# A change to a kernel

A Trainium2 kernel in raw Bass. Each change is traced through the code before it is run; then its result is given, and at the end why.

## The inputs

The reference program's inputs, by name, type and shape:

~~~text
x: float32 [8, 256, 128]
ctx_1024: float32 [8, 256, 128]
g_xattn: float32 [4]
g_ffn: float32 [4]
L0_xattn_Wq: float32 [128, 128]
L0_xattn_bq: float32 [128]
L0_xattn_Wk: float32 [128, 128]
L0_xattn_bk: float32 [128]
L0_xattn_Wv: float32 [128, 128]
L0_xattn_bv: float32 [128]
L0_xattn_Wo: float32 [128, 128]
L0_xattn_bo: float32 [128]
L0_ffn_Wr: float32 [128, 8]
L0_ffn_br: float32 [8]
L0_ffn_W_up: float32 [4, 128, 341]
L0_ffn_b_up: float32 [4, 341]
L0_ffn_W_down: float32 [8, 341, 128]
L0_ffn_b_down: float32 [8, 128]
L1_xattn_ln_gamma: float32 [128]
L1_xattn_ln_beta: float32 [128]
L1_xattn_w_q: float32 [128, 1024]
L1_xattn_w_kv: float32 [128, 2048]
L1_xattn_w_out: float32 [1024, 128]
L1_xattn_b_out: float32 [128]
L1_xattn_gate: float32 [1]
L1_ffn_W_fc: float32 [512, 128]
L1_ffn_ln_w: float32 [512]
L1_ffn_ln_b: float32 [512]
L1_ffn_W_proj: float32 [128, 512]
L2_xattn_Wq: float32 [128, 128]
L2_xattn_Wk: float32 [128, 128]
L2_xattn_Wv: float32 [128, 128]
L2_xattn_Wp: float32 [128, 128]
L2_xattn_bp: float32 [128]
L2_ffn_W1: float32 [8, 128, 512]
L2_ffn_b1: float32 [8, 512]
L2_ffn_W2: float32 [8, 512, 128]
L2_ffn_b2: float32 [8, 128]
L2_ffn_Wr: float32 [128, 8]
L2_ffn_br: float32 [8]
L3_xattn_W_proj: float32 [128, 128]
L3_xattn_b_proj: float32 [128]
L3_ffn_router_w: float32 [128, 8]
L3_ffn_up_w: float32 [8, 128, 512]
L3_ffn_down_w: float32 [8, 512, 128]
~~~

## The kernel

This version passes the check below. Parts that the changes do not touch are left out, as marked.

~~~python
import numpy as np
import concourse.bass as bass
from concourse import mybir
from contextlib import ExitStack
F32 = mybir.dt.float32
F32R = mybir.dt.float32r
BF16 = mybir.dt.bfloat16
I32 = mybir.dt.int32
ALU = mybir.AluOpType
ACT = mybir.ActivationFunctionType
AX = mybir.AxisListType
P = 128
B, S, D = 8, 256, 128
TPB = S // P
NT = B * TPB
H = 16
DH = D // H
HU = H // 2
RING = 4
NEG = -1e30
LN_EPS = 1e-5
class Chip:
    def __init__(self, nc, ctx, arrays):
        self.nc, self.ctx, self.a = nc, ctx, arrays
        self.sublayer_sems = []
        sb = self.sb
        self.x = sb("x_res", [P, NT, D])
        self.xnT = sb("xnT", [P, NT, P])
        self.ident = sb("ident", [P, P])
        self.identb = sb("identb", [P, P], BF16)
        self.ones = sb("ones", [P, P])
        self.zrow = sb("zrow", [2, S])
        self.mhalf = sb("mhalf", [P, NT])
        self.gates_t = sb("gates_t", [P, 8])
        self.banks = [ctx.enter_context(nc.psum_tensor(f"bank{i}", [P, 512], F32)) for i in range(8)]
    def sb(self, name, shape, dt=F32):
        return self.ctx.enter_context(self.nc.sbuf_tensor(name, shape, dt))
    def sem(self, name):
        return self.ctx.enter_context(self.nc.semaphore(name))
# ... lines 40 to 52 left out
def need(eng, sem, value):
    if value > 0:
        eng.wait_ge(sem, value)
# ... lines 56 to 59 left out
def start_block(c, weights):
    nc, a = c.nc, c.a
    x_in, const, gate_in, gate_t = (c.sem(s) for s in ("x_loaded", "consts_ready", "gates_loaded", "gates_ready"))
    stats, rstd_ready, xn_ready, xT_ready, xnT_ready = (
        c.sem(s) for s in ("ln0_stats", "ln0_rstd", "ln0_xn", "ln0_xT", "ln0_xnT"))
    with ExitStack() as own:
        sb = lambda n, s: own.enter_context(nc.sbuf_tensor(n, s, F32))
# ... lines 67 to 69 left out
        ve = sb("ln0_ve", [P, NT])
        xn = sb("ln0_xn_t", [P, 2, 4, D])
        with nc.Block() as block:
            @block.sync
            def _(sp):
                sp.dma_start(c.x[:], a["x"]).then_inc(x_in, 16)
                sp.dma_start(c.gates_t[:, 0:4], a["g_xattn"].partition_broadcast(P)).then_inc(gate_in, 16)
                sp.dma_start(c.gates_t[:, 4:8], a["g_ffn"].partition_broadcast(P)).then_inc(gate_in, 16)
                for sem, dst, src in weights:
                    sp.dma_start(dst, src).then_inc(sem, 16)
            @block.gpsimd
            def _(g):
                g.memset(c.ones[:], 1.0).then_inc(const, 1)
# ... lines 83 to 85 left out
                g.affine_select(out=c.ident[:], in_=c.ones[:], compare_op=ALU.is_equal, fill=0.0, base=0,
# ... lines 87 to 90 left out
                g.tensor_scalar(ve[:], mv[:, :, 1], LN_EPS, None, ALU.add).then_inc(rstd_ready, 1)
                g.wait_ge(rstd_ready, 1)
                g.tensor_tensor(rstd[:], ve[:], c.mhalf[:], ALU.pow).then_inc(rstd_ready, 1)
# ... lines 94 to 123 left out
def attention(c, L, w, gate, window=0, rope=False):
    nc = c.nc
    W = P + window if window else S
    lo = [0, S - W]
    scale = float(1.0 / np.sqrt(DH))
    NPS, TPS, PA, PB, OPB, MISC = c.banks[0:2], c.banks[2:4], c.banks[4], c.banks[5], c.banks[6], c.banks[7]
    U = 2 * B
    pre = f"L{L}_"
    sem = lambda n: c.sublayer_sem(pre + n)
    (ct_in0, ct_in1, proj_q, proj_v, split_q, va_ready, stacked0, stacked1, n_ready, max_ready, shT_ready, sh_ready,
     shifted, t_ready, p_ready, pv_ready, o_ready, trT_ready, rc_ready, cn_ready, cnT_ready, cnT_copied,
     po_ready, resid, st_ready, mv_ready, rstd_ready, xn_ready, xT_ready, xnT_ready, zeroed, kf_ready, tmp_ready, tmp2) = (
        sem(n) for n in (
            "ctx_loaded0", "ctx_loaded1", "qk_projected", "v_projected", "qk_split", "v_ready", "stacked0",
            "stacked1", "scores_ready", "max_ready", "maxT_ready", "shift_ready", "shift_stacked",
            "scoresT_ready", "probs_ready", "pv_ready", "ctx_copied", "ctx_turned", "recip_ready", "ctx_normed",
            "ctxT_ready", "ctxT_copied", "out_ready", "resid_ready", "ln_stats", "ln_mv", "ln_rstd", "ln_xn",
            "ln_xT", "ln_xnT", "zeroed", "k_roped", "k_turned", "v_turned"))
    ct_in, stacked = [ct_in0, ct_in1], [stacked0, stacked1]
    with ExitStack() as own:
        sb = lambda n, s, d=F32: own.enter_context(nc.sbuf_tensor(pre + n, s, d))
        ct = sb("ct", [P, 2, S])
        parts = sb("parts", [P, 4, S], F32R)
        kf = sb("kf", [P, 3, S]) if rope else None
# ... lines 148 to 154 stand in the diff
        pt = sb("pt", [P, 4, TPB, S])
        os_ = sb("os", [P, 2, S])
        rc = sb("rc", [P, 2, TPB, 4])
        cn = sb("cn", [P, TPB, D])
        cnT = sb("cnT", [P, S])
        st = sb("st", [P, TPB, 6])
        mv = sb("mv", [P, TPB, 2])
        ve = sb("ve", [P, TPB])
        rstd = sb("rstd", [P, TPB])
        xn = sb("xn", [P, TPB, D])
        with nc.Block() as block:
            @block.sync
            def _(sp):
                def load_ctx(b):
                    if b >= 2:
                        sp.wait_ge(proj_v, b - 1)
                    sp.dma_start(ct[:, b % 2, :], c.a["ctxT"][:, b * S:(b + 1) * S]).then_inc(ct_in[b % 2], 16)
                def stack(u):
# ... lines 173 to 178 stand in the diff
                            sp.dma_start(dst[DH * term:DH * (term + 1), r, :, :].bitcast(F32), src).then_inc(stacked[u % 2], 16)
                    sp.dma_start(QS[24:26, r, :, :].bitcast(F32), c.zrow[:].unsqueeze(1).broadcast_to([2, HU, S])).then_inc(stacked[u % 2], 16)
                def shift(u):
                    sp.wait_ge(sh_ready, 2 * (u + 1))
                    sp.wait_ge(n_ready, (u + 1) * HU)
                    for k in range(2):
# ... lines 185 to 203 stand in the diff
                    xs = c.xnT[:, TPB * b:TPB * (b + 1), :].rearrange("p t n -> p (t n)")
                    need(pe, split_q, 4 * b)
                    if b >= 1:
                        pe.wait_ge(va_ready, b)
                    pe.wait_ge(ct_in[b % 2], 16 * (b // 2 + 1))
                    pe.matmul(PA[:, 0:S], w["WqT"], xs, start=True, stop=True)
                    m = pe.matmul(PA[:, S:2 * S], w["WkT"], ct[:, b % 2, :], start=True, stop=True)
                    if rope:
                        m = pe.matmul(PB[:, 0:S], w["WkTs"], ct[:, b % 2, :], start=True, stop=True)
                    m.then_inc(proj_q, 1)
                    if rope:
                        pe.wait_ge(tmp_ready, 2 * b + 2)
                    for t in range(TPB):
                        tok = ct[:, b % 2, t * P:(t + 1) * P]
                        m = pe.matmul(PB[:, t * D:(t + 1) * D], tok, w["WvT"], start=True, stop=True)
                        if rope:
                            m = pe.matmul(PB[:, (2 + t) * D:(3 + t) * D], tok, w["WvTs"], start=True, stop=True)
                    m.then_inc(proj_v, 1)
                def scores(u, h):
                    n, r = u * HU + h, u % RING
# ... lines 224 to 226 left out
                    for t in range(TPB):
                        o = NPS[n % 2][:, t * W:(t + 1) * W]
                        m = pe.matmul(o, QS[:, r, h, t * P:(t + 1) * P], KS[:, r, h, lo[t]:lo[t] + W],
# ... lines 230 to 233 left out
                def scores_t(u, h):
                    n, r = u * HU + h, u % RING
                    need(pe, p_ready, n - 1)
                    if h == 0:
                        pe.wait_ge(shifted, 32 * (u + 1))
                    for t in range(TPB):
                        o = TPS[n % 2][:, t * W:(t + 1) * W]
                        m = pe.matmul(o, KS[:, r, h, t * P:(t + 1) * P], QS[:, r, h, lo[t]:lo[t] + W],
                                      start=True, stop=not window)
                        if window:
                            m = pe.matmul(o, c.identb[:], w["mask"][:, t, :], start=False, stop=True)
                    m.then_inc(t_ready, 1)
                def pv(u, g):
                    G = 2 * u + g
                    pe.wait_ge(p_ready, 4 * (G + 1))
                    need(pe, o_ready, G)
                    pe.wait_ge(va_ready, u // 2 + 1)
                    for t in range(TPB):
                        for j in range(4):
                            n = 4 * G + j
                            h = n % H
                            m = pe.matmul(OPB[32 * j:32 * j + 32, lo[t]:lo[t] + W], va[:, u // 2 % 3, t, h, :],
                                          pt[:, n % 4, t, 0:W], start=(t == 0), stop=(t == 1),
                                          skip_group_check=bool(window))
                    m.then_inc(pv_ready, 1)
                def turn_max(u):
                    pe.wait_ge(max_ready, (u + 1) * HU)
                    need(pe, cn_ready, 2 * (u - 2) + 1)
                    for t in range(TPB):
                        m = pe.transpose(MISC[0:HU, t * P:(t + 1) * P], mx[:, u % 2, :, t], c.ident[:])
                    m.then_inc(shT_ready, 1)
                def turn_ctx(u, g):
                    G = 2 * u + g
                    pe.wait_ge(o_ready, G + 1)
                    need(pe, cn_ready, G)
                    for t in range(TPB):
                        m = pe.transpose(MISC[:, t * P:(t + 1) * P], os_[:, G % 2, t * P:(t + 1) * P], c.ident[:])
                    m.then_inc(trT_ready, 1)
                def turn_normed(b):
                    pe.wait_ge(cn_ready, 4 * (b + 1))
                    for t in range(TPB):
                        m = pe.transpose(MISC[:, t * P:(t + 1) * P], cn[:, t, :], c.ident[:])
                    m.then_inc(cnT_ready, 1)
                def out(b):
                    pe.wait_ge(cnT_copied, b + 1)
                    for t in range(TPB):
                        pe.matmul(MISC[:, t * D:(t + 1) * D], cnT[:, t * P:(t + 1) * P], w["WoT"],
                                  start=True, stop=False)
                        m = pe.matmul(MISC[:, t * D:(t + 1) * D], c.ones[0:1, :], w["bo"], start=False, stop=True)
                    m.then_inc(po_ready, 1)
                def turn_ln(b):
                    pe.wait_ge(xn_ready, 2 * (b + 1))
# ... lines 286 to 293 stand in the diff
                for t in range(U + 6):
                    N, T, T3 = t < U, 0 <= t - 2 < U, 0 <= t - 3 < U
                    b4, b5 = (t - 4) // 2, (t - 5) // 2
                    for h in range(HU):
                        if N:
                            scores(t, h)
                        if T:
                            scores_t(t - 2, h)
                        if h == 1:
                            if T3:
                                pv(t - 3, 1)
                            if 0 <= t - 1 < U:
                                turn_max(t - 1)
                        if h == 2 and t % 2 == 1 and 0 <= b5 < B:
                            need(pe, sh_ready, 2 * min(t, U))
                            turn_ln(b5)
                        if h == 3 and T3:
                            need(pe, sh_ready, 2 * min(t, U))
# ... lines 312 to 318 stand in the diff
                        if h == 5 and T:
                            pv(t - 2, 0)
                        if h == 6 and t % 2 == 0 and 0 <= b4 < B:
                            out(b4)
                        if h == 7 and T:
                            if t % 2 == 0 and b4 >= 0:
                                pe.wait_ge(resid, b4 + 1)
                            if t % 2 == 1:
                                need(pe, cn_ready, 2 * (t - 3) + 2)
                            need(pe, sh_ready, 2 * min(t, U))
                            turn_ctx(t - 2, 0)
            @block.scalar
            def _(act):
                def split(b):
                    act.wait_ge(proj_q, b + 1)
                    if b >= 1:
                        act.wait_ge(stacked[0], 16 * 7 * b)
                        act.wait_ge(stacked[1], 16 * 7 * b)
                    act.activation(parts[:, 0, :], PA[:, 0:S], ACT.Identity, bias=w["bq"]).then_inc(split_q, 1)
                    if rope:
                        act.wait_ge(kf_ready, b + 1)
                        act.copy(parts[:, 2, :], kf[:, 2, :]).then_inc(split_q, 1)
                    else:
                        act.activation(parts[:, 2, :], PA[:, S:2 * S], ACT.Identity, bias=w["bk"]).then_inc(split_q, 1)
                def exps(u, h):
                    n = u * HU + h
                    act.wait_ge(t_ready, n + 1)
                    need(act, pv_ready, n // 4)
                    src = TPS[n % 2][:, 0:TPB * W]
                    if window:
                        src = src.rearrange("p (t n) -> p t n", t=TPB)
                    else:
                        src = src.rearrange("p (t n) -> p t n", t=TPB)
                    act.activation(pt[:, n % 4, :, 0:W], src, ACT.Exp, scale=scale).then_inc(p_ready, 1)
                def copy_ctx(u, g):
                    G = 2 * u + g
                    act.wait_ge(pv_ready, G + 1)
                    need(act, trT_ready, G - 1)
                    act.copy(os_[:, G % 2, :], OPB[:, 0:S]).then_inc(o_ready, 1)
                def copy_normed(b):
                    act.wait_ge(cnT_ready, b + 1)
                    need(act, po_ready, b)
                    act.copy(cnT[:], MISC[:, 0:S]).then_inc(cnT_copied, 1)
                def copy_ln(b):
                    act.wait_ge(xT_ready, b + 1)
                    act.copy(c.xnT[:, TPB * b:TPB * (b + 1), :].rearrange("p t n -> p (t n)"),
                             MISC[:, 0:S]).then_inc(xnT_ready, 1)
                for s, all_loads in w["loaded"]:
                    act.wait_ge(s, all_loads)
                split(0)
                for t in range(U + 6):
                    T, T3 = 0 <= t - 2 < U, 0 <= t - 3 < U
                    b4, b5 = (t - 4) // 2, (t - 5) // 2
                    for h in range(HU):
                        if T:
                            exps(t - 2, h)
                        if h == 1 and T3:
# ... lines 376 to 392 stand in the diff
                    g.wait_ge(rstd_ready, 2 * b + 1)
                    g.tensor_tensor(rstd[:], ve[:], c.mhalf[:, 0:TPB], ALU.pow).then_inc(rstd_ready, 1)
            @block.vector
            def _(v):
                v3 = lambda ap: ap.rearrange("p (t h d) -> p t h d", t=TPB, h=H)
                def split(b):
                    v.wait_ge(proj_q, b + 1)
                    if rope:
                        v.wait_ge(split_q, 4 * b + 1)
                        v.tensor_tensor(kf[:, 0, :], PA[:, S:2 * S], w["cosT"], ALU.mult).then_inc(tmp_ready, 1)
                        v.tensor_tensor(kf[:, 1, :], PB[:, 0:S], w["sinT"], ALU.mult).then_inc(tmp_ready, 1)
                        v.wait_ge(tmp_ready, 2 * b + 2)
                        if b >= 1:
                            v.wait_ge(split_q, 4 * b)
                        v.tensor_tensor(kf[:, 2, :], kf[:, 0, :], kf[:, 1, :], ALU.add).then_inc(kf_ready, 1)
                    v.wait_ge(split_q, 4 * b + 2)
                    v.scalar_tensor_tensor(parts[:, 1, :], PA[:, 0:S], w["bq"], parts[:, 0, :].bitcast(F32),
                                           ALU.add, ALU.subtract).then_inc(split_q, 1)
                    if rope:
                        v.wait_ge(kf_ready, b + 1)
                        v.tensor_tensor(parts[:, 3, :], kf[:, 2, :], parts[:, 2, :].bitcast(F32),
                                        ALU.subtract).then_inc(split_q, 1)
                    else:
                        v.scalar_tensor_tensor(parts[:, 3, :], PA[:, S:2 * S], w["bk"],
# ... lines 417 to 423 stand in the diff
                        src = PB[:, :].rearrange("p (s t d) -> p s t d", s=2, t=TPB)
                        for s in range(2):
                            v.tensor_tensor(vt[:, s], src[:, s], w["cs"][:, s], ALU.mult).then_inc(tmp2, 1)
                        v.wait_ge(tmp2, 2 * b + 2)
                        x3 = lambda s: vt[:, s].rearrange("p t (h d) -> p t h d", h=H)
                        for t in range(TPB):
                            i = v.tensor_tensor(dst[:, t], x3(0)[:, t], x3(1)[:, t], ALU.add)
                        i.then_inc(va_ready, 1)
                    else:
                        for t in range(TPB):
                            if w["bv"] is None:
                                i = v.tensor_copy(dst[:, t], v3(PB[:, 0:S])[:, t])
                            else:
                                i = v.tensor_tensor(dst[:, t], v3(PB[:, 0:S])[:, t],
                                                    w["bv"].rearrange("p (h d) -> p h d", h=H), ALU.add)
                        i.then_inc(va_ready, 1)
                def maxima(u, h):
                    n = u * HU + h
# ... lines 442 to 444 left out
                    v.tensor_reduce(mx[:, u % 2, h, :], NPS[n % 2][:, 0:TPB * W].rearrange("p (t n) -> p t n", t=TPB),
                                    AX.X, ALU.max).then_inc(max_ready, 1)
                def shift(u):
                    v.wait_ge(shT_ready, u + 1)
                    need(v, shifted, 32 * (u - 1))
                    v.tensor_scalar(sh[:, u % 2, 0, :], MISC[0:HU, 0:S], -1.0, None, ALU.mult).then_inc(sh_ready, 1)
                    v.wait_ge(sh_ready, 2 * u + 1)
                    v.scalar_tensor_tensor(sh[:, u % 2, 1, :], MISC[0:HU, 0:S], -1.0,
# ... lines 453 to 467 left out
                                            ALU.mult)
                    i.then_inc(cn_ready, 1)
                def finish(b):
                    v.wait_ge(po_ready, b + 1)
                    xs = c.x[:, TPB * b:TPB * (b + 1), :].rearrange("p t n -> p (t n)")
                    v.scalar_tensor_tensor(xs, MISC[:, 0:S], gate, xs, ALU.mult, ALU.add).then_inc(resid, 1)
                    v.wait_ge(resid, b + 1)
                    for t in range(TPB):
                        v.bn_stats(st[:, t, :], c.x[:, TPB * b + t, :]).then_inc(st_ready, 1)
                    v.wait_ge(st_ready, 2 * (b + 1))
                    for t in range(TPB):
                        v.bn_aggr(mv[:, t, :], st[:, t, :]).then_inc(mv_ready, 1)
                def normalise(b):
                    v.wait_ge(mv_ready, 2 * (b + 1))
                    v.wait_ge(rstd_ready, 2 * (b + 1))
                    need(v, xT_ready, b)
# ... lines 484 to 493 stand in the diff
                    for h in range(HU):
                        if h == 0 and t % 2 == 1 and 0 <= b5 < B:
                            normalise(b5)
                        if h == 1 and 0 <= t - 1 < U:
                            shift(t - 1)
                        if N:
# ... lines 500 to 506 stand in the diff
                        if h == 7 and T:
                            norm_ctx(t - 2, 0)
def layer_norm_tail(c, own, pre, double=None):
    nc = c.nc
    sb = lambda n, s, d=F32: own.enter_context(nc.sbuf_tensor(pre + n, s, d))
    return dict(st=sb("st", [P, 4, 6]), mv=sb("mv", [P, 4, 2]), ve=sb("ve", [P, 4]), rstd=sb("rstd", [P, 4]),
                xn=sb("xn", [P, 4, D]))
def ffn(c, L, w, tgate, E, per_group, act_f, rule, double=None):
    nc = c.nc
    F = w["F"]
    FT = (F + P - 1) // P
    fm = [min(P, F - P * f) for f in range(FT)]
    CH = 4
    NC = NT // CH
    groups = E // per_group
    K = [(q, g) for q in range(NC) for g in range(groups)]
    UB, YB, GB, LB = c.banks[0:4], c.banks[4:6], c.banks[6], c.banks[7]
    pre = f"F{L}_"
    sem = lambda n: c.sublayer_sem(pre + n)
    (stepg2, xn1_ready) = (sem("gate_zeroed"), sem("ln_xn1"))
    (lg_ready, step, stepg, stepa, stepp, gates_ready, up_ready, h_ready, y_ready, added, gT_ready, gT_copied, bias_ready,
     bias_added, st_ready, mv_ready, rstd_ready, xn_ready, xT_ready, xnT_ready) = (sem(n) for n in (
# ... lines 529 to 531 left out
    with ExitStack() as own:
        sb = lambda n, s, d=F32: own.enter_context(nc.sbuf_tensor(pre + n, s, d))
# ... lines 534 to 543 left out
        st, mv, ve, rstd, xn = (ln[k] for k in ("st", "mv", "ve", "rstd", "xn"))
# ... lines 545 to 560 left out
        with nc.Block() as block:
# ... lines 562 to 632 left out
            def _(act):
# ... lines 634 to 636 left out
                act.activation(pr[:], pr[:], ACT.Exp).then_inc(stepa, 1)
# ... lines 638 to 650 left out
            def _(g):
# ... lines 652 to 655 left out
                for n in range(NC * rounds):
                    g.wait_ge(mv_ready, 4 * (n + 1))
                    g.tensor_scalar(ve[:], mv[:, :, 1], LN_EPS, None, ALU.add).then_inc(rstd_ready, 1)
                    g.wait_ge(rstd_ready, 2 * n + 1)
                    g.tensor_tensor(rstd[:], ve[:], c.mhalf[:, 0:4], ALU.pow).then_inc(rstd_ready, 1)
            @block.vector
            def _(v):
# ... lines 663 to 740 left out
                def stats(q, n, src):
                    for t in range(CH):
                        v.bn_stats(st[:, t, :], src(t)).then_inc(st_ready, 1)
# ... lines 744 to 746 left out
                def normalise(q, n, src):
# ... lines 748 to 750 left out
                    for t in range(CH):
                        v.tensor_scalar(xn[:, t, :], src(t), mv[:, t, 0:1], rstd[:, t:t + 1], ALU.subtract,
# ... lines 753 to 786 left out
def copy_ln(c, act, q, xT_ready, xnT_ready, bank, double):
    act.wait_ge(xT_ready, q + 1)
    dst = c.xnT[:, 4 * q:4 * (q + 1), :].rearrange("p t n -> p (t n)")
    if double:
        act.activation(dst, bank[:, :], ACT.Identity, bias=double[1], scale=double[0]).then_inc(xnT_ready, 1)
    else:
        act.copy(dst, bank[:, :]).then_inc(xnT_ready, 1)
def ternary_ffn(c, w, tgate):
# ... lines 795 to 801 left out
    sem = lambda n: c.sublayer_sem(pre + n)
    xh_all = sem("x_high")
    (prep, prep_pe, xs_ready, up_ready, g_ready, st_ready, mv_ready, rs_ready, hn_ready, hT_ready, hh_ready, hl_ready,
     y_ready, y_copied, yT_ready, added, st2_ready, mv2_ready, rs2_ready, xn_ready, xT_ready, xnT_ready) = (
        sem(n) for n in (
# ... lines 807 to 810 left out
    with ExitStack() as own:
        sb = lambda n, s, d=F32: own.enter_context(nc.sbuf_tensor(pre + n, s, d))
# ... lines 813 to 831 left out
        st, mv, ve, rstd, xn = (ln[k] for k in ("st", "mv", "ve", "rstd", "xn"))
        WF, WP = w["WfT"], w["WpT"].rearrange("p (j d) -> p j d", j=FT)
        with nc.Block() as block:
            @block.tensor
            def _(pe):
# ... lines 837 to 839 left out
                pe.matmul(LB[:, 0:2], c.ones[:], sums[:], start=True, stop=True).then_inc(prep_pe, 1)
# ... lines 841 to 893 left out
            def _(act):
# ... lines 895 to 897 left out
                for t in range(NT + 12):
# ... lines 899 to 902 left out
                    if 0 <= t - 2 < NT:
# ... lines 904 to 906 left out
                        for j in range(FT):
                            i = act.activation(hh[:, n // CH % 2, j, n % CH, :], HB[n % 2][:, j * P:(j + 1) * P],
                                               ACT.Copy, scale=w["lnw"][:, j:j + 1])
# ... lines 910 to 918 left out
            def _(g):
                a, b = 0, 0
                for t in range(NT + 12):
# ... lines 922 to 927 left out
                    if t - 7 >= 0 and (t - 7) % CH == CH - 1 and (t - 7) // CH < NC:
                        q = (t - 7) // CH
                        g.wait_ge(mv2_ready, CH * (q + 1))
                        g.tensor_scalar(ve[:], mv[:, :, 1], LN_EPS, None, ALU.add).then_inc(rs2_ready, 1)
                        g.wait_ge(rs2_ready, 2 * q + 1)
                        g.tensor_tensor(rstd[:], ve[:], c.mhalf[:, 0:4], ALU.pow).then_inc(rs2_ready, 1)
            @block.vector
            def _(v):
# ... lines 936 to 953 left out
                for j in range(FT):
                    i = v.tensor_scalar(lnb[:, j, :], c.ones[:], w["lnb"][:, j:j + 1], None, ALU.mult)
# ... lines 956 to 1007 left out
def wide_attention(c, w, gate):
# ... lines 1009 to 1011 left out
    M = B * NP
# ... lines 1013 to 1015 left out
    sem = lambda n: c.sublayer_sem(pre + n)
    (ct0, ct1, zeroed, gate_ready, qk_ready, hi_ready, lo_ready, n_ready, max_ready, p_ready, rc_ready, norm_ready,
     tr_ready, pt_ready, pv_ready, o_ready, vp_ready, v_ready, po_ready, resid, st_ready, mv_ready, rstd_ready,
     xn_ready, xT_ready, xnT_ready) = (sem(n) for n in (
         "ctx_loaded0", "ctx_loaded1", "zeroed", "gate_ready", "qk_projected", "split_high", "split_low",
         "scores_ready", "max_ready", "exp_ready", "recip_ready", "probs_normed", "probs_turned", "probsT_ready",
         "pv_ready", "ctx_copied", "v_projected", "v_ready", "out_ready", "resid_ready", "ln_stats", "ln_mv",
         "ln_rstd", "ln_xn", "ln_xT", "ln_xnT"))
    ct_in = [ct0, ct1]
    with ExitStack() as own:
        sb = lambda n, s, d=F32: own.enter_context(nc.sbuf_tensor(pre + n, s, d))
# ... lines 1027 to 1036 left out
        pt = sb("pt", [P, 4, TPB, S])
# ... lines 1038 to 1042 left out
        ve = sb("ve", [P, TPB])
        rstd = sb("rstd", [P, TPB])
        xn = sb("xn", [P, TPB, D])
        with nc.Block() as block:
            @block.sync
            def _(sp):
                for b in range(B):
                    if b >= 2:
                        sp.wait_ge(qk_ready, NP * (b - 1))
                        sp.wait_ge(vp_ready, 4 * (b - 1))
                    sp.dma_start(ct[:, b % 2, :], c.a["ctxT"][:, b * S:(b + 1) * S]).then_inc(ct_in[b % 2], 16)
            @block.tensor
            def _(pe):
                def project(m):
                    b, p = divmod(m, NP)
                    need(pe, lo_ready, 3 * m)
                    pe.wait_ge(ct_in[b % 2], 16 * (b // 2 + 1))
                    xs = c.xnT[:, TPB * b:TPB * (b + 1), :].rearrange("p t n -> p (t n)")
                    pe.matmul(QKB[:, 0:S], w["Wq"][:, p * P:(p + 1) * P], xs, start=True, stop=True)
                    pe.matmul(QKB[:, S:2 * S], w["Wk"][:, p * P:(p + 1) * P], ct[:, b % 2, :],
                              start=True, stop=True).then_inc(qk_ready, 1)
# ... lines 1064 to 1069 left out
                def scores(n):
# ... lines 1071 to 1073 left out
                    need(pe, p_ready, 2 * (n - 1))
# ... lines 1075 to 1090 left out
                def pv(m):
# ... lines 1092 to 1095 left out
                    for k in range(TPB):
                        for s in range(2):
                            h = 2 * p + s
                            i = pe.matmul(OB[W64 * s:W64 * (s + 1), 0:S], vv[:, b % 2, k, h * W64:(h + 1) * W64],
                                          pt[:, (2 * m + s) % 4, k, :], start=(k == 0), stop=(k == 1))
                    i.then_inc(pv_ready, 1)
                def out(b):
                    pe.wait_ge(o_ready, NP * (b + 1))
                    need(pe, xnT_ready, b)
                    for t in range(TPB):
# ... lines 1106 to 1109 left out
                        i = pe.matmul(o, c.ones[0:1, :], w["bo"], start=False, stop=True)
# ... lines 1111 to 1118 left out
                project(0)
                for m in range(M + 8):
                    b, p = divmod(m, NP)
                    for s in range(2):
# ... lines 1123 to 1128 left out
                        if s == 0 and m + 1 < M:
                            project(m + 1)
# ... lines 1131 to 1134 left out
                    if 3 <= p < 7 and b + 1 < B:
                        project_v(b + 1, p - 3)
                    if m >= 12 and (m - 12) % NP == 0 and (m - 12) // NP < B:
                        out((m - 12) // NP)
                    if m >= 15 and (m - 15) % NP == 0 and (m - 15) // NP < B:
                        turn_ln((m - 15) // NP)
            @block.scalar
            def _(act):
                def split(m):
                    act.wait_ge(qk_ready, m + 1)
                    need(act, n_ready, 2 * (m - 1))
                    for s in range(2):
                        r = slice(W64 * s, W64 * (s + 1))
                        act.activation(qh[r, m % 2, s, :], QKB[r, 0:S], ACT.Copy, scale=SC).then_inc(hi_ready, 1)
                    act.copy(kh[:, m % 2, :], QKB[:, S:2 * S]).then_inc(hi_ready, 1)
                def copy_v(b, i):
                    t, half = divmod(i, 2)
                    act.wait_ge(vp_ready, 4 * b + i + 1)
                    need(act, pv_ready, NP * (b - 1))
# ... lines 1154 to 1158 left out
                act.activation(g2[:], g2[:], ACT.Copy, scale=gate).then_inc(gate_ready, 1)
                act.wait_ge(zeroed, 2)
                split(0)
                for m in range(M + 8):
                    b, p = divmod(m, NP)
                    for s in range(2):
                        n = 2 * m + s
                        if m < M:
                            act.wait_ge(max_ready, n + 1)
                            need(act, tr_ready, n - 3)
                            for t in range(TPB):
                                act.activation(pn[:, n % 4, t, :], NPS[n % 2][:, t * S:(t + 1) * S], ACT.Exp,
                                               bias=nm[:, n % 4, t:t + 1],
                                               accum_out=sm[:, n % 4, t:t + 1]).then_inc(p_ready, 1)
# ... lines 1173 to 1175 left out
                        if s == 0 and m + 1 < M:
                            split(m + 1)
                        if s == 1 and 0 <= m - 3 < M:
                            k = m - 3
                            act.wait_ge(pv_ready, k + 1)
# ... lines 1181 to 1183 left out
                    if 3 <= p < 7 and b + 1 < B:
                        copy_v(b + 1, p - 3)
                    if m >= 15 and (m - 15) % NP == 0 and (m - 15) // NP < B:
# ... lines 1187 to 1191 left out
            def _(g):
                g.memset(ql[:].bitcast(F32), 0.0).then_inc(zeroed, 1)
                for m in range(M + 8):
# ... lines 1195 to 1201 left out
                    if m >= 13 and (m - 13) % NP == 0 and (m - 13) // NP < B:
                        k = (m - 13) // NP
                        g.wait_ge(mv_ready, 2 * (k + 1))
                        g.tensor_scalar(ve[:], mv[:, :, 1], LN_EPS, None, ALU.add).then_inc(rstd_ready, 1)
                        g.wait_ge(rstd_ready, 2 * k + 1)
                        g.tensor_tensor(rstd[:], ve[:], c.mhalf[:, 0:TPB], ALU.pow).then_inc(rstd_ready, 1)
            @block.vector
            def _(v):
                def split(m):
                    v.wait_ge(hi_ready, 3 * (m + 1))
                    for s in range(2):
                        r = slice(W64 * s, W64 * (s + 1))
                        v.scalar_tensor_tensor(ql[r, m % 2, s, :], QKB[r, 0:S], SC, qh[r, m % 2, s, :].bitcast(F32),
                                               ALU.mult, ALU.subtract).then_inc(lo_ready, 1)
                    v.tensor_tensor(kl[:, m % 2, :], QKB[:, S:2 * S], kh[:, m % 2, :].bitcast(F32),
                                    ALU.subtract).then_inc(lo_ready, 1)
                def recip(n):
                    v.wait_ge(p_ready, 2 * (n + 1))
                    v.reciprocal(rs[:, n % 4, :], sm[:, n % 4, :]).then_inc(rc_ready, 1)
                v.memset(qh[:].bitcast(F32), 0.0).then_inc(zeroed, 1)
                for s, all_loads in w["loaded"]:
                    v.wait_ge(s, all_loads)
                v.wait_ge(zeroed, 2)
                split(0)
                for m in range(M + 8):
                    for s in range(2):
# ... lines 1228 to 1234 left out
                        if 0 <= n - 4 < 2 * M:
                            k = n - 4
                            v.wait_ge(tr_ready, k + 1)
                            need(v, pv_ready, k // 2 - 1)
                            v.tensor_copy(pt[:, k % 4].rearrange("p t n -> p (t n)"), TRS[k % 2][:, :]).then_inc(pt_ready, 1)
                    if m + 1 < M:
                        split(m + 1)
                    if m >= 12 and (m - 12) % NP == 0 and (m - 12) // NP < B:
# ... lines 1243 to 1254 left out
                    if m >= 14 and (m - 14) % NP == 0 and (m - 14) // NP < B:
# ... lines 1256 to 1262 left out
def window_mask(c, name, window):
    W = P + window
    m = c.sb(name, [P, TPB, W], BF16)
    return m, window
def build_masks(c, masks):
    nc = c.nc
    made = c.sem("masks_made")
    with nc.Block() as block:
        @block.gpsimd
        def _(g):
            n = 0
            for m, window in masks:
# ... lines 1275 to 1277 left out
                W = P + window
                for t in range(TPB):
                    off = window * t
                    g.affine_select(out=m[:, t, :], in_=m[:, t, :], compare_op=ALU.is_ge, fill=NEG,
                                    base=off + window, pattern=[[-1, W]], channel_multiplier=1).then_inc(made, 1)
                    n += 1
                    g.wait_ge(made, n)
                    g.affine_select(out=m[:, t, :], in_=m[:, t, :], compare_op=ALU.is_ge, fill=NEG,
                                    base=window - off, pattern=[[1, W]], channel_multiplier=-1).then_inc(made, 1)
                    n += 1
                    g.wait_ge(made, n)
def program(nc, a, out, stages=range(8)):
    with ExitStack() as ctx:
        c = Chip(nc, ctx, a)
        stored = c.sem("stored")
        weights = []
        def load(name, shape, src, sems, place=None, after=None):
            t = c.sb("w_" + name, shape, F32)[:] if place is None else place
            if not sems:
                sems.append([c.sem("ld_" + name), 0])
            sems[0][1] += 16
            (weights if after is None else late[after]).append((sems[0][0], t, src))
# ... lines 1300 to 1303 left out
        W = {}
        if 0 in stages:
# ... lines 1306 to 1315 left out
            W[0] = w
        def cst(key, shape, l):
            return load(key, shape, a[key], l)
        if 1 in stages:
# ... lines 1320 to 1331 left out
            W[1] = w
        if 2 in stages:
            l = []
            W[2] = dict(Wq=load("L1Wq", None, a["L1_Wq"], l, middle[:, 0:1024]), Wk=load("L1Wk", None, a["L1_Wkv"][:, 0:1024], l, middle[:, 1024:2048]),
# ... lines 1336 to 1338 left out
        if 3 in stages:
            l = []
            W[3] = dict(WfT=load("F1Wf", None, a["F1_WfT"], l, middle[:, 4096:4608]), WpT=load("F1Wp", None, a["F1_WpT"], l, middle[:, 4608:5120]),
                        lnw=load("F1lnw", [P, 4], a["F1_lnw"], l), lnb=load("F1lnb", [P, 4], a["F1_lnb"], l), loaded=l)
        if 4 in stages:
# ... lines 1344 to 1351 left out
            W[4] = w
        if 6 in stages:
# ... lines 1354 to 1359 left out
            m = window_mask(c, "mask64b", 64) if 0 not in stages else (W[0]["mask"],)
# ... lines 1361 to 1364 left out
            W[6] = w
# ... lines 1366 to 1368 left out
        def load_late(stage):
            with nc.Block() as block:
                @block.sync
                def _(sp):
                    for s, t, src in late[stage]:
                        sp.dma_start(t, src).then_inc(s, 16)
        if 5 in stages:
# ... lines 1376 to 1384 left out
            W[5] = w
        if 7 in stages:
# ... lines 1387 to 1392 left out
            W[7] = w
        start_block(c, weights)
        build_masks(c, masks)
        if 0 in stages:
            attention(c, 0, W[0], c.gates_t[:, 0:1], window=64)
            c.end_sublayer()
        if 1 in stages:
            w = W[1]
# ... lines 1401 to 1403 left out
        if 2 in stages:
            wide_attention(c, W[2], c.gates_t[:, 1:2])
            c.end_sublayer()
        if 3 in stages:
            ternary_ffn(c, W[3], c.gates_t[:, 5:6])
            c.end_sublayer()
        load_late(3)
        if 4 in stages:
            attention(c, 2, W[4], c.gates_t[:, 2:3], rope=True)
            c.end_sublayer()
        if 5 in stages:
            ffn(c, 2, W[5], c.gates_t[:, 6:7], 8, 1, ACT.Gelu, "first")
            c.end_sublayer()
        if 6 in stages:
            attention(c, 3, W[6], c.gates_t[:, 3:4], window=64)
            c.end_sublayer()
        if 7 in stages:
            ffn(c, 3, W[7], c.gates_t[:, 7:8], 8, 1, ACT.Gelu_apprx_tanh, "four")
            c.end_sublayer()
        with nc.Block() as block:
            @block.sync
            def _(sp):
                sp.dma_start(out, c.x[:]).then_inc(stored, 16)
                sp.wait_ge(stored, 16)
def feature_first(w):
    return w.reshape(*w.shape[:-1], 2, HU, DH).swapaxes(-1, -2).reshape(w.shape)
def layout(i):
# ... lines 1431 to 1433 left out
    o["ctxT"] = i["ctx_1024"].reshape(B * S, D).T
# ... lines 1435 to 1461 left out
    turned = lambda w: np.stack([w[..., 1::2], w[..., 0::2]], -1).reshape(w.shape)
# ... lines 1463 to 1474 left out
    o["rope_cs"] = np.stack([cos, sin]).reshape(2, TPB, P, D).transpose(2, 0, 1, 3)
# ... lines 1476 to 1483 left out
    o["L1_ln"] = np.stack([i["L1_xattn_ln_gamma"], i["L1_xattn_ln_beta"]], 1)
    return {k: np.ascontiguousarray(v) for k, v in o.items()}
def kernel(**inputs):
# ... lines 1487 to 1495 left out
    return np.ascontiguousarray(y.transpose(1, 0, 2)).reshape(B, S, D)
~~~

## The check

Each version is built for the chip and then run in the instruction-level simulator with its race detector on. The run must end, and the outputs must be finite and agree with the reference within bounds. A version can fail by a data race, a semaphore race, a deadlock, NaN or inf, wrong values, a read of memory that it has not written, or a refusal by the build. The simulator fills memory that was never written with NaN and refuses most reads of bytes that still belong to an earlier tile.

## Change 1, to the kernel above

~~~diff
--- before.py
+++ after.py
@@ -148,7 +148,7 @@
         vt = sb("vt", [P, 2, TPB, D]) if rope else None
         QS = sb("q_stack", [P, RING, HU, S], F32R)
         KS = sb("k_stack", [P, RING, HU, S], F32R)
-        filled, ones_in = sem("stacks_cleared"), sem("stack_ones")
+        q_cleared, k_cleared = sem("q_stack_cleared"), sem("k_stack_cleared")
         va = sb("va", [P, 3, TPB, H, 32])
         mx = sb("mx", [P, 2, HU, TPB])
         sh = sb("sh", [HU, 2, 2, S], F32R)
@@ -173,6 +173,9 @@
                     b, hf, r = u // 2, u % 2, u % RING
                     sp.wait_ge(split_q, 4 * (b + 1))
                     need(sp, t_ready, (u - RING + 1) * HU)
+                    if u < RING:
+                        sp.wait_ge(q_cleared, u + 1)
+                        sp.wait_ge(k_cleared, u + 1)
                     for term, (qp, kp) in enumerate(((0, 2), (1, 2), (0, 3))):
                         for dst, part in ((QS, qp), (KS, kp)):
                             src = parts[hf * 64:hf * 64 + 64, part, :].bitcast(F32)
@@ -185,19 +188,15 @@
                         sp.dma_start(QS[24 + k:25 + k, u % RING, :, :].bitcast(F32), sh[:, u % 2, k, :].bitcast(F32)).then_inc(shifted, 16)
                 load_ctx(0)
                 load_ctx(1)
-                sp.wait_ge(filled, 2)
-                for r in range(RING):
-                    for k in range(2):
-                        sp.dma_start(KS[24 + k:25 + k, r, :, :].bitcast(F32), c.ones[0:HU * S // P, :]).then_inc(ones_in, 16)
                 stack(0)
                 stack(1)
                 for t in range(U + 2):
                     if t % 2 == 0 and t // 2 + 2 < B:
                         load_ctx(t // 2 + 2)
+                    if t >= 1 and t + 1 < U:
+                        stack(t + 1)
                     if t >= 1 and t - 1 < U:
                         shift(t - 1)
-                    if t >= 1 and t + 1 < U:
-                        stack(t + 1)
             @block.tensor
             def _(pe):
                 def project(b):
@@ -286,8 +285,6 @@
                     for t in range(TPB):
                         m = pe.transpose(MISC[:, t * P:(t + 1) * P], xn[:, t, :], c.ident[:])
                     m.then_inc(xT_ready, 1)
-                pe.wait_ge(zeroed, 2)
-                pe.wait_ge(ones_in, 16 * 2 * RING)
                 for s, all_loads in w["loaded"]:
                     pe.wait_ge(s, all_loads)
                 project(0)
@@ -312,7 +309,7 @@
                             if t % 2 == 1 and b5 >= 0:
                                 pe.wait_ge(xnT_ready, b5 + 1)
                             turn_ctx(t - 3, 1)
-                        if h == 3 and t % 2 == 0 and t // 2 + 1 < B:
+                        if h == 5 and t % 2 == 0 and t // 2 + 1 < B:
                             project(t // 2 + 1)
                         if h == 4 and t % 2 == 0 and 0 <= b4 < B:
                             turn_normed(b4)
@@ -376,17 +373,18 @@
                             copy_ctx(t - 3, 1)
                         if h == 2 and t % 2 == 1 and 0 <= b5 < B:
                             copy_ln(b5)
-                        if h == 3 and t % 2 == 0 and t // 2 + 1 < B:
-                            split(t // 2 + 1)
                         if h == 4 and t % 2 == 0 and 0 <= b4 < B:
                             copy_normed(b4)
+                        if h == 5 and t % 2 == 0 and t // 2 + 1 < B:
+                            split(t // 2 + 1)
                         if h == 5 and T:
                             copy_ctx(t - 2, 0)
             @block.gpsimd
             def _(g):
-                g.memset(QS[:].bitcast(F32), 0.0).then_inc(filled, 1)
+                g.memset(QS[:, 0].bitcast(F32), 0.0).then_inc(q_cleared, 1)
                 g.memset(va[:], 1.0).then_inc(zeroed, 1)
-                g.memset(ve[:], 0.0).then_inc(zeroed, 1)
+                for r in range(1, RING):
+                    g.memset(QS[:, r].bitcast(F32), 0.0).then_inc(q_cleared, 1)
                 for b in range(B):
                     g.wait_ge(mv_ready, 2 * (b + 1))
                     g.tensor_scalar(ve[:], mv[:, :, 1], LN_EPS, None, ALU.add).then_inc(rstd_ready, 1)
@@ -417,7 +415,7 @@
                                                parts[:, 2, :].bitcast(F32), ALU.add, ALU.subtract).then_inc(split_q, 1)
                     v.wait_ge(proj_v, b + 1)
                     if b == 0:
-                        v.wait_ge(zeroed, 2)
+                        v.wait_ge(zeroed, 1)
                     need(v, pv_ready, 4 * (b - 2))
                     dst = va[:, b % 3, :, :, 0:DH]
                     if rope:
@@ -484,10 +482,12 @@
                     for t in range(TPB):
                         v.tensor_scalar(xn[:, t, :], c.x[:, TPB * b + t, :], mv[:, t, 0:1], rstd[:, t:t + 1],
                                         ALU.subtract, ALU.mult).then_inc(xn_ready, 1)
-                v.memset(KS[:].bitcast(F32), 0.0).then_inc(filled, 1)
+                v.memset(KS[:, 0].bitcast(F32), 1.0).then_inc(k_cleared, 1)
                 for s, all_loads in w["loaded"]:
                     v.wait_ge(s, all_loads)
                 split(0)
+                for r in range(1, RING):
+                    v.memset(KS[:, r].bitcast(F32), 1.0).then_inc(k_cleared, 1)
                 for t in range(U + 6):
                     N, T, T3 = t < U, 0 <= t - 2 < U, 0 <= t - 3 < U
                     b4, b5 = (t - 4) // 2, (t - 5) // 2
@@ -500,7 +500,7 @@
                             maxima(t, h)
                         if h == 3 and T3:
                             norm_ctx(t - 3, 1)
-                        if h == 3 and t % 2 == 0 and t // 2 + 1 < B:
+                        if h == 5 and t % 2 == 0 and t // 2 + 1 < B:
                             split(t // 2 + 1)
                         if h == 6 and t % 2 == 0 and 0 <= b4 < B:
                             finish(b4)
~~~

### Trace

1. Hunks in order.
- h1: semaphores `filled` and `ones_in` become `q_cleared` and `k_cleared`.
- h2: for u < 4, `stack(u)` also waits for both at u+1.
- h3: the `filled` wait and the eight ones DMAs into KS rows 24 and 25 go. In the SP loop `stack(t + 1)` moves ahead of `shift(t - 1)`.
- h4: PE drops its `zeroed` and `ones_in` waits.
- h5: PE's `project` moves from h == 3 to h == 5.
- h6: ACT's `split` moves from h == 3 to h == 5. On GpSimd QS is cleared slot by slot, and the clear of `ve` is dropped.
- h7: Vector waits `zeroed` 1 instead of 2.
- h8: KS is set to 1.0 slot by slot, with slots 1 to 3 after `split(0)`.
- h9: Vector's `split` moves to h == 5.

2. h1 and h8, values. Stack DMAs write rows 8·term to 8·term+8 for three terms, so rows 0 to 23 of both QS and KS. QS rows 24 and 25 get zeros from `zrow` and later the shift. KS rows 24 and 25 keep 1.0, which is what the removed DMAs put there. Rows 26 to 127 hold 0 in QS and 1 in KS, so each product is 0. Does the 1.0 fill outside rows 24 and 25 disturb a score? It does not, because `g.memset(QS[:, 0].bitcast(F32), 0.0)` and, for slots 1 to 3, `g.memset(QS[:, r].bitcast(F32), 0.0)` together cover every slot. The Vector memset is a legal SBUF write, like the 0.0 one it replaces in form.

3. h2, clear before stack. `sp.wait_ge(q_cleared, u + 1)` for u = 0..3 needs 1, 2, 3, 4. GpSimd increments once for slot 0, then three times for slots 1 to 3. Each Q7 core takes the instructions in order and an instruction completes when all eight cores have finished, so count u+1 covers slot u. Vector gives 1 before `split(0)` and 2 to 4 after it, in a strict FIFO queue. For u ≥ 4 the slot was cleared by the stack of u-4. The stack DMAs write after these waits, and their completion raises `stacked`. Where PE waits for `stacked` is in left-out lines (224 to 226).

4. h8, can `stack(1)` starve? It needs `k_cleared` 2, which comes after Vector's `split(0)`. That split waits for `proj_q` 1, `split_q` 2, `proj_v` 1 and `zeroed` 1. PE's `project(0)` needs weights and `ct_in`, and in the rope case `tmp_ready` 2, produced by Vector's split itself after ACT's first `split_q`. ACT's `split(0)` waits for no stack (`if b >= 1`). None of these depends on `stack(1)`, so this startup completes.

5. h4, h6 and h7, dropped waits. PE reads `va` only in `pv`, after `pe.wait_ge(va_ready, u // 2 + 1)`. Vector raises that after `v.wait_ge(zeroed, 1)`, and the only increment of `zeroed` left is the memset of `va`. So PE is ordered through Vector. `ve` is wholly written by `g.tensor_scalar(ve[:], ...)` before `g.tensor_tensor(rstd[:], ve[:], ...)`, which waits `rstd_ready` 2·b+1. The clear was not needed for its contents.

6. h3, SP order. At t=1 `stack(2)` waits `split_q` 8, that is split(1), placed in trip 0. Then `shift(0)` waits `sh_ready` 2 and `n_ready` 8, and PE needs `shifted` 32 at trip 2. At t=3 `stack(4)` waits `split_q` 12, that is split(2) in trip 2, and `t_ready` 8, scores_t of unit 0 in trip 2. `shift(2)` behind it is first needed by `scores_t(2, 0)` in trip 4. For t=15 `stack` is skipped (t+1 = 16) and only `shift(14)` runs. The reorder is sound provided split(2) itself finishes in trip 2. That moves the question to the h == 5 placement.

7. h5, h6 and h9, trip t=0. T is false, so ACT issues no `exps`. PE reaches `project(1)` at h=5 with `split_q` 4 and `va_ready` 1. ACT reaches split(1) once `stacked[0]` and `stacked[1]` are 112. Vector follows after maxima(0, 5). The trip passes with or without rope.

8. Trip t=2, without rope (stages 0 and 6). PE at h=5 issues scores(2,5), scores_t(0,5), then `project(2)`, then `pv(0, 0)`, because the project line stands above `if h == 5 and T: pv(t - 2, 0)`. `project(2)` waits `split_q` 8, `va_ready` 2 and `ct_in`. These come from split(1), already done in trip 0, and from the load. No wait on split(2) exists here, so PE goes on to `pv(0, 0)`.

ACT meanwhile stands at exps(0,4): `need(act, pv_ready, n // 4)` with n=4 asks `pv_ready` 1, and that is `pv(0, 0)`. It arrives, ACT does exps 4 and 5, and then split(2). No cycle.

9. Trip t=2 with rope (stage 4, `rope=True`). Does PE's `project` now hold up `pv(0, 0)`? In `project(2)` there is `if rope: pe.wait_ge(tmp_ready, 2 * b + 2)`, b=2, so `tmp_ready` 6. split(0) and split(1) gave 4; the other two come from Vector's split(2), from the two multiplies into `kf`. Before these stands `v.wait_ge(split_q, 4 * b + 1)`, that is 9. The ninth increment is ACT's `parts[:, 0, :]` activation in split(2).

ACT issues split(2) at h=5 of trip 2, after exps(0,4) and exps(0,5) in its FIFO queue. exps(0,4) waits `pv_ready` 1. The first increment of `pv_ready` is `pv(0, 0)`: PE issues it at h=5 of trip 2, after `project(2)` in program order. No `pv(t - 3, 1)` precedes it, since T3 is false at t=2.

So PE waits on Vector, Vector on ACT, ACT on PE's later instruction. The sequencer blocks at the wait, and the Trainium skill says MATMULs start and complete in program order. Could another increment satisfy any link? `tmp_ready` is raised only by those two multiplies (the `vt` products raise `tmp2`), and `split_q` stands at 8 after split(1). No.

10. The placement before the change, for contrast. At h=3 ACT had done exps(0,0) to exps(0,3), where n // 4 = 0 asks nothing at u=0. At a middle trip t=8, u=6, n=51 asks `pv_ready` 12, whose last increment `pv(5, 1)` PE issued at h=1. So split could run there. Crossing from h=3 to h=5 passes the `pv(u, 0)` dependence of exps(u, 4).

11. Remaining places. The waits of Vector at h=5 (maxima first, then split) add nothing to the cycle beyond step 9. Stage 0 runs earlier without rope, and its new clears and stack order close by steps 2 to 8, apart from the left-out wait of step 3.

12. Weighing. The cycle in the rope sublayer holds on every schedule, since each link is a program-order fact plus a semaphore with a single source. Nothing earlier among the printed lines produces a race or a wrong value. The forecast is that the run stops in stage 4, trip 2, with PE on `tmp_ready` 6, Vector on `split_q` 9 and ACT on `pv_ready` 1.

Verdict before the run: it deadlocks (chance of passing: 3 in 100).

### Result

The version deadlocked.

~~~text
DeadlockException: Deadlock detected!
simulate(): machine quiescent with 36 timeline(s) still parked — deadlock:
  core 0 I-12009: parked on SemWait { wait: SyncWait { sync_type: semaphore, id: 231, ant_name: Some("L2_qk_split"), wait_mode: sem_ge_imm, wait_value: Some(12), wait_reg: None }, receive_overhead_ns: 0 }
  core 0 I-12300: parked on SemWait { wait: SyncWait { sync_type: semaphore, id: 123, ant_name: Some("L2_k_turned"), wait_mode: sem_ge_imm, wait_value: Some(6), wait_reg: None }, receive_overhead_ns: 29 }
  core 0 I-13778: parked on SemWait { wait: SyncWait { sync_type: semaphore, id: 242, ant_name: Some("L2_pv_ready"), wait_mode: sem_ge_imm, wait_value: Some(1), wait_reg: None }, receive_overhead_ns: 8 }
  core 0 I-14325: parked on SemWait { wait: SyncWait { sync_type: semaphore, id: 252, ant_name: Some("L2_ln_mv"), wait_mode: sem_ge_imm, wait_value: Some(2), wait_reg: None }, receive_overhead_ns: 35 }
[cut]
~~~

## Trying a fix

Step 9 found this fault. I-12300 is its PE wait, `L2_k_turned` (`tmp_ready`) 6; I-13778 is ACT's `L2_pv_ready` 1; I-12009 is SP's `stack(4)` on `L2_qk_split` 12. Vector's entry is cut. PE must issue `pv(t - 2, 0)` before `project`, which keeps the h == 5 placement.

~~~diff
--- before.py
+++ after.py
@@ -310,10 +310,10 @@
                                 pe.wait_ge(xnT_ready, b5 + 1)
                             turn_ctx(t - 3, 1)
-                        if h == 5 and t % 2 == 0 and t // 2 + 1 < B:
-                            project(t // 2 + 1)
                         if h == 4 and t % 2 == 0 and 0 <= b4 < B:
                             turn_normed(b4)
                         if h == 5 and T:
                             pv(t - 2, 0)
+                        if h == 5 and t % 2 == 0 and t // 2 + 1 < B:
+                            project(t // 2 + 1)
                         if h == 6 and t % 2 == 0 and 0 <= b4 < B:
                             out(b4)
~~~

`pv(0, 0)` asks `p_ready` 4 and `va_ready` 1, both available before `exps(0, 4)`. It frees ACT for `split(2)`, then Vector raises `tmp_ready` to 6 and `project(2)` ends. Later even trips repeat this, and `stack` asks only for earlier trips' work. `pv` and `project` use different banks, so no new bank conflict arises. The remaining risk is a race from the slot clears or the new stack order, hidden in left-out waits; it weighs little. Chance of passing: 88 in 100.

The patched version passed the check.

The pass confirms that the new PE order breaks the cycle; the patched version was not run on a chip. It cures the fault with every clear, the SP order and the h == 5 places kept; `project` now stands behind the waits of `pv`. "PE must issue `pv(t - 2, 0)`" is too strong: by the printed code, ACT's `split` ahead of `exps(u, 4)` would also do, untested. No hunk was tested alone.

## Why change 1 failed

The rule is from the code: a wait must not stand, on its own queue, before an instruction that its producer waits for, directly or through another engine. Before the change, `project` and both `split` calls stood at h == 3, where ACT had asked for no `pv` newer than the one issued at h == 1. A chip would hang too: the Trainium skill keeps MATMULs in program order and ACT and Vector strict FIFO, and lists unsatisfiable semaphore waits among the causes of hangs.

The trace in hindsight. The forecast of a deadlock was right, and step 9 decided it. Its wait of Vector for 9 is not among the printed lines of the message and follows from the code.

Step 12 is false where it says each link has "a semaphore with a single source": `split_q` is raised by ACT twice and Vector twice per batch. The cycle stands because Vector's own increments follow its wait for 9.

Step 3 is false where it says that for u ≥ 4 the slot "was cleared by the stack of u-4": the clear is the memset that the first stack into the slot waited for. Step 3, and the exception in step 11, rested on the left-out wait of `scores`. The result settles the doubt of step 6: `stack(4)` parks because split(2) never finishes. The pass of the patched version found no fault in the cleared slots or the new SP order in the simulator.

To carry over. When work with a handshake to other engines moves in program order, check on each engine which waits now stand before its part, and whether an instruction that feeds one of them stands, on any queue, behind a wait of the moved work. Do this for every variant, here `rope`, since only that one adds the wait for `tmp_ready` inside `project`.
